# A change to a kernel

A Trainium2 kernel in raw Bass. Each change is traced through the code before it is run; then its result is given, and at the end why.

## The inputs

The reference program's inputs, by name, type and shape:

~~~text
x: float32 [4, 1024, 256]
ctx_2048: float32 [4, 64, 512]
L0_attn_w_qkva: float32 [256, 768]
L0_attn_gamma: float32 [256]
L0_xattn_Wq: float32 [256, 1024]
L0_xattn_Wkv: float32 [512, 2048]
L0_xattn_null_kv: float32 [2, 64]
L0_xattn_Wout: float32 [1024, 256]
L0_xattn_ln_scale: float32 [256]
L0_xattn_ln_bias: float32 [256]
L0_ffn_w_gate: float32 [1024, 256]
L0_ffn_w_up: float32 [1024, 256]
L0_ffn_w_down: float32 [256, 1024]
~~~

## The kernel

This version passes the check below. Parts that the changes do not touch are left out, as marked.

~~~python
from contextlib import ExitStack
import concourse.bass as bass
from concourse import mybir
F32 = mybir.dt.float32
F32R = mybir.dt.float32r
BF16 = mybir.dt.bfloat16
I16 = mybir.dt.int16
ALU = mybir.AluOpType
ACT = mybir.ActivationFunctionType
AX = mybir.AxisListType
P = 128
MAGIC = 12582912.0
QMAX = 127.0
CLIP = 1e-5
def decoder_layer(nc, x, ctx_in, w_qkva, gamma, Wq, Wkv, null_kv, Wout, ln_scale, ln_bias,
                  w_gate, w_up, w_down, out):
    B, N, D = x.shape
    MK, CTX = ctx_in.shape[1:]
    INNER = Wq.shape[1]
    DH = null_kv.shape[1]
    H = INNER // DH
    FI = w_gate.shape[0]
    T = B * N // P
    TB = N // P
    KD = D // P
    GT = 4
    GN = GT * P
    NG = T // GT
    HC = INNER // P
    J = MK + 1
    BANKS_S = 4
    HB = H // BANKS_S
    CC = CTX // P
    FC = FI // P
    BM = B * MK
# ... lines 36 to 38 left out
    with ExitStack() as stack:
        def sbuf(name, shape, dt=F32):
            return stack.enter_context(nc.sbuf_tensor(name, shape, dt))
        def sem(name):
            return stack.enter_context(nc.semaphore(name))
        psum = stack.enter_context(nc.psum_tensor("psum", [P, 8, 512], F32))
        def bank(b, n=512):
            return psum[:, b, 0:n]
        def banks(b, n):
            return psum[:, b:b + n, :]
        xs = sbuf("xs", [P, T, D])
        VW = sbuf("VW", [P, B, HC, D])
        NP = 5 * H
# ... lines 52 to 59 left out
        expo = sbuf("expo", [P, 2 * GT])
        wscale = sbuf("wscale", [P, 3])
        rstd2 = sbuf("rstd2", [P, T])
        nmr2 = sbuf("nmr2", [P, T])
# ... lines 64 to 72 left out
        nmr1 = sbuf("nmr1", [P, 2, GT])
        st2 = sbuf("st2", [P, GT, 6])
        mv2 = sbuf("mv2", [P, GT, 2])
        ve2 = sbuf("ve2", [P, GT])
        nk_bc = sbuf("nk_bc", [P, DH])
        mnull = sbuf("mnull", [P, KD, H])
        nv = sbuf("nv", [P, 1])
        absum = sbuf("absum", [P, 3])
        wrecip = sbuf("wrecip", [P, 3])
        mx = sbuf("mx", [P, 2, H // 2])
        den = sbuf("den", [P, H])
        rden = sbuf("rden", [P, 2, H])
        st3 = sbuf("st3", [P, 6])
        mv3 = sbuf("mv3", [P, 2, 2])
        sc3 = sbuf("sc3", [P, 2, 3])
        st4 = sbuf("st4", [P, 2, 6])
        mv4 = sbuf("mv4", [P, 2, 2])
        sc4 = sbuf("sc4", [P, 2, 3])
        amax = sbuf("amax", [P, 2, 2])
        qs = sbuf("qs", [P, 2, 2])
        qr = sbuf("qr", [P, 2, 2])
        zw = sbuf("zw", [P, 2, 2])
        hw = sbuf("hw", [P, 4])
        with ExitStack() as early:
            region_w = early.enter_context(nc.sbuf_tensor("region_w", [P, KD * B * H * J], F32))
            region_a = early.enter_context(nc.sbuf_tensor("region_a", [P, GT * D + 4 * KD * GN], F32))
            w1hi = early.enter_context(nc.sbuf_tensor("w1hi", [P, KD, 3 * D], F32R))
            w1lo = early.enter_context(nc.sbuf_tensor("w1lo", [P, KD, 3 * D], F32R))
            xT1hi = early.enter_context(nc.sbuf_tensor("xT1hi", [P, 2, KD, GN], F32R))
            xT1lo = early.enter_context(nc.sbuf_tensor("xT1lo", [P, 2, KD, GN], F32R))
            region_b = early.enter_context(nc.sbuf_tensor("region_b", [P, 2048 + 9216], F32))
        Mhi = sbuf("Mhi", [P, KD, B, H * J], F32R)
        Mlo = sbuf("Mlo", [P, KD, B, H * J], F32R)
        region_c = sbuf("region_c", [P, 3968])
        xT2hi = sbuf("xT2hi", [P, 2, KD, 2 * P], F32R)
        xT2lo = sbuf("xT2lo", [P, 2, KD, 2 * P], F32R)
        region_d = sbuf("region_d", [P, 9216])
        def carve(region, spec):
            views, at = {}, 0
            for name, n in spec:
                views[name] = region[:, at:at + n]
                at += n
            assert at <= region.shape[1], (at, region.shape)
            return views
        GD = GT * D
# ... lines 118 to 123 left out
        nvsel = c["nvsel"]
        sg3 = c["sg"]
        n3 = c["n"].bitcast(BF16).rearrange("p (r d) -> p r d", r=2)
        f = carve(region_b, [("wq", KD * INNER), ("wout", HC * D), ("ctx", 2 * CTX),
# ... lines 128 to 140 left out
        WN = FI * D // P
# ... lines 142 to 248 left out
        pT0_ready = sem("pT0_ready")
        pT1_ready = sem("pT1_ready")
        out_psum = sem("out_psum")
        st3_done = sem("st3_done")
        mv3_done = sem("mv3_done")
        ve3_done = sem("ve3_done")
        rstd3_done = sem("rstd3_done")
        nmr3_done = sem("nmr3_done")
        y2_ready = sem("y2_ready")
        y2_scaled = sem("y2_scaled")
        y2_biased = sem("y2_biased")
        x2_done = sem("x2_done")
        st4_done = sem("st4_done")
        mv4_done = sem("mv4_done")
        ve4_done = sem("ve4_done")
        rstd4_done = sem("rstd4_done")
        nmr4_done = sem("nmr4_done")
        z_ready = sem("z_ready")
        zmax_done = sem("zmax_done")
        qs_done = sem("qs_done")
        qr_done = sem("qr_done")
        hw_done = sem("hw_done")
        zw_done = sem("zw_done")
        zq_done = sem("zq_done")
        n3_ready = sem("n3_ready")
        nT_ready = [sem(f"nT_ready{i}") for i in range(2)]
        gate_psum = sem("gate_psum")
        up_psum = sem("up_psum")
        silu_ready = sem("silu_ready")
        h_ready = sem("h_ready")
        hmax_done = sem("hmax_done")
        hq_done = sem("hq_done")
        nh_ready = sem("nh_ready")
        nhT_ready = [sem(f"nhT_ready{i}") for i in range(2)]
        down_psum = sem("down_psum")
        x3_done = sem("x3_done")
        stored = sem("stored")
        def positive(value):
            return not isinstance(value, int) or value > 0
        def registers(eng, *values):
            return [value if isinstance(value, int) else eng.to_reg(value) for value in values]
        def tiles(eng, step, first, lo, hi, last, unroll):
            for n in range(first, lo):
                step(n, n % unroll)
            with eng.Fori(lo // unroll, hi // unroll) as i:
                for u in range(unroll):
                    step(unroll * i + u, u)
            for n in range(hi, last):
                step(n, n % unroll)
        def exists(n, count):
            return not isinstance(n, int) or 0 <= n < count
        def upto(n, count):
            return min(n, count) if isinstance(n, int) else n
        def filling(n):
            return isinstance(n, int) and n < 1
        def late(n):
            return isinstance(n, int) and n >= T
        def hidden(n):
            return h3[1 if isinstance(n, int) and n >= T - 5 and (n - (T - 5)) % 2 == 0 else 0]
        def half(n):
            return n >> 1
        def batch(n):
            b = n >> (TB.bit_length() - 1)
            return b if isinstance(b, int) else b.with_bounds(min_val=0, max_val=B - 1)
        S1 = (-2, 2, NG - 2, NG + 1, 2)
        def steps(step):
            for n in range(-2, T + 7):
                step(n, n % 4)
        block = stack.enter_context(nc.Block())
        @block.sync
        def _(sp):
# ... lines 320 to 322 left out
            sp.dma_start(gcol[:, :], gamma.rearrange("(k p) -> p k", p=P),
                 allow_slow_non_contiguous=True) \
                .then_inc(gcol_loaded, 16)
            sp.dma_start(xs[:, GT * 1:GT * 2, :], x_t[:, GT * 1:GT * 2, :]).then_inc(x_loaded[1], 16)
# ... lines 327 to 352 left out
            sp.dma_start(lb_bc[:, :], ln_bias.rearrange("(o d) -> o d", o=1).broadcast_to([P, D])) \
                .then_inc(ln_loaded, 16)
            def stages2_3(n, u4):
                u, v = u4 % 2, 1 - u4 % 2
                if exists(n - 6, T):
                    sp.wait_ge(nh_ready, n - 5)
                    if positive(n - 7):
                        sp.wait_ge(down_psum, n - 7)
                    sp.dma_start_transpose(nhT3[u], nh3).then_inc(nhT_ready[u], 16)
                if exists(n - 3, T):
                    sp.wait_ge(n3_ready, n - 2)
                    if positive(n - 4):
                        sp.wait_ge(up_psum, n - 4)
                    sp.dma_start_transpose(nT3[:, v, :, :], n3[:, v, :]).then_inc(nT_ready[v], 16)
                if exists(n - 7, T):
                    sp.wait_ge(x3_done, n - 6)
                    sp.dma_start(out_t[:, n - 7, :], xs[:, n - 7, :]).then_inc(stored, 16)
# ... lines 370 to 372 left out
        def _(pool):
# ... lines 374 to 384 left out
            def rounded(i):
                pool.wait_ge(wrecip_done, 1)
                pool.tensor_scalar(raw[i], raw[i], wrecip[:, i:i + 1], MAGIC, ALU.mult, ALU.add) \
                    .then_inc(magic_added, 1)
                pool.wait_ge(magic_added, i + 1)
                pool.tensor_scalar(raw[i], raw[i], 1.0, -MAGIC, ALU.mult, ALU.add).then_inc(round_done, 1)
            def stage1(g, u):
                if exists(g + 2, NG):
# ... lines 393 to 406 left out
            pool.wait_ge(ln_loaded, 32)
            def stages2_3(n, u4):
                u, v = u4 % 2, 1 - u4 % 2
                if exists(n - 1, T):
                    pool.wait_ge(y2_ready, n)
                    pool.tensor_tensor(y2[:, v, :], y2[:, v, :], ls_bc[:, :], ALU.mult).then_inc(y2_scaled, 1)
                    pool.wait_ge(y2_scaled, n)
                    pool.tensor_tensor(y2[:, v, :], y2[:, v, :], lb_bc[:, :], ALU.add).then_inc(y2_biased, 1)
# ... lines 415 to 434 left out
                if exists(n - 2, T):
# ... lines 436 to 438 left out
                    if positive(free):
                        pool.wait_ge(z_ready, free)
                    pool.tensor_scalar(sc4[:, u, 0:1], mv4[:, u, 1:2], 1e-5, None, ALU.add).then_inc(ve4_done, 1)
                    pool.wait_ge(ve4_done, n - 1)
                    pool.tensor_tensor(sc4[:, u, 1:2], sc4[:, u, 0:1], expo[:, 0:1], ALU.pow).then_inc(rstd4_done, 1)
# ... lines 444 to 448 left out
                if exists(n, T):
                    count, = registers(pool, n + 1)
                    pool.wait_ge(consts_set, 2)
                    pool.wait_ge(mv3_done, count)
                    pool.tensor_scalar(sc3[:, u, 0:1], mv3[:, u, 1:2], 1e-6, None, ALU.add).then_inc(ve3_done, 1)
                    pool.wait_ge(ve3_done, n + 1)
                    pool.tensor_tensor(sc3[:, u, 1:2], sc3[:, u, 0:1], expo[:, 0:1], ALU.pow).then_inc(rstd3_done, 1)
                    count, = registers(pool, n + 1)
                    pool.wait_ge(consts_set, 2)
                    pool.wait_ge(rstd3_done, count)
                    pool.tensor_scalar(sc3[:, u, 2:3], mv3[:, u, 0:1], sc3[:, u, 1:2], -1.0, ALU.mult, ALU.mult) \
                        .then_inc(nmr3_done, 1)
                if exists(n - 3, T):
                    count, = registers(pool, n - 2)
                    pool.wait_ge(consts_set, 2)
                    pool.wait_ge(qr_done, count)
                    pool.tensor_scalar(z3[:, v, :], z3[:, v, :], qr[:, v, 1:2], MAGIC, ALU.mult, ALU.add) \
                        .then_inc(zq_done, 1)
                    pool.wait_ge(zq_done, n - 2)
                    if positive(n - 4):
                        pool.wait_ge(nT_ready[v], 16 * ((n - 3) // 2))
                    pool.tensor_scalar(n3[:, v, :], z3[:, v, :], 1.0, -MAGIC, ALU.mult, ALU.add) \
                        .then_inc(n3_ready, 1)
            steps(stages2_3)
        @block.scalar
        def _(act):
            act.preload_act_table(ACT.Sigmoid)
            def stage1(g, u):
                v = 1 - u
# ... lines 478 to 489 left out
                if exists(g + 2, NG):
# ... lines 491 to 493 left out
                    for t in range(GT):
                        act.activation(xn1[u][:, t, :], xs[:, (g + 2) * GT + t, :], ACT.Identity,
                                       bias=nmr1[:, u, t:t + 1], scale=r1[:, u, t:t + 1]).then_inc(xn1_done, 1)
                if isinstance(g, int) and g == NG - 1:
                    act.wait_ge(ctxT_psum, 1)
# ... lines 499 to 502 left out
            for k in range(KD):
                act.activation(w1hi[:, k, :], w1[:, k, :], ACT.Copy, scale=gcol[:, k:k + 1]).then_inc(w1_hi, 1)
            tiles(act, stage1, *S1)
            act.preload_act_table(ACT.Exp)
            act.wait_ge(wT_psum, 1)
            act.activation(wgT[:, :, :].rearrange("p k n -> p (k n)"),
                           banks(2, 2).rearrange("p b n -> p (b n)").bitcast(BF16), ACT.Copy).then_inc(wgT_ready, 1)
            act.wait_ge(wqT_psum, 1)
            act.activation(wqT[:, 0:HC // 2, :].rearrange("p c n -> p (c n)"),
                           banks(2, 2).rearrange("p b n -> p (b n)"), ACT.Copy, scale=DH ** -0.5) \
                .then_inc(wqT0_ready, 1)
            act.wait_ge(wT_psum, 3)
            act.activation(wdT[:, :, :].rearrange("p k n -> p (k n)"),
                           banks(6, 2).rearrange("p b n -> p (b n)").bitcast(BF16), ACT.Copy).then_inc(wdT_ready, 1)
            def put_bd_upper(i):
                act.wait_ge(fT_psum, i + 1)
                act.wait_ge(bd_zero, 1)
                if positive(i - 1):
                    act.wait_ge(fold_psum, i - 1)
                act.activation(bd[0:DH, i % 2, :, 0, :],
                               psum[0:DH, i % 2, 0:BM].rearrange("p (b j) -> p b j", b=B), ACT.Copy) \
                    .then_inc(bd_upper, 1)
            def put_fold_odd(i):
                act.wait_ge(fold_psum, i + 1)
                pair = i % HC
                src = bank(3 + 2 * (i % 2))
                if i < HC:
                    dst = Mhi[:, 1, :, 2 * pair * J:(2 * pair + 2) * J].rearrange("p b (h j) -> p b h j", h=2)
                    act.activation(dst[:, :, :, 0:MK], src.rearrange("p (b h j) -> p b h j", b=B, h=2),
                                   ACT.Copy).then_inc(fold_odd, 1)
                else:
                    act.activation(VW[:, 2:4, pair, :], src.rearrange("p (b n) -> p b n", b=2), ACT.Copy) \
                        .then_inc(fold_odd, 1)
            def norm2(n, slot):
                act.activation(xn2[:, slot, :], xs[:, n, :], ACT.Identity, bias=nmr2[:, bass.ds(n, 1)],
                               scale=rstd2[:, bass.ds(n, 1)]).then_inc(xn2_ready, 1)
            def norm2_pair(q, r):
                if positive(q - 1):
                    act.wait_ge(xT2_psum, q - 1)
                norm2(2 * q, 2 * r)
                norm2(2 * q + 1, 2 * r + 1)
            def xT2_pair(q, r):
                act.wait_ge(xT2_psum, q + 1)
                if positive(4 * q - 4):
                    act.wait_ge(sim_psum, 4 * q - 4)
                act.activation(xT2hi[:, r, :, :], bank(6).rearrange("p (k n) -> p k n", k=KD), ACT.Copy) \
                    .then_inc(xT2_ready, 1)
            def norm_out(n, v):
                act.wait_ge(nmr3_done, n)
                if positive(n - 2):
                    act.wait_ge(x2_done, n - 2)
                act.activation(y2[:, v, :], bank(7, D), ACT.Identity, bias=sc3[:, v, 2:3],
                               scale=sc3[:, v, 1:2]).then_inc(y2_ready, 1)
            def silu_gate(n, v):
                act.wait_ge(gate_psum, n - 4)
                act.wait_ge(zw_done, n - 4)
                if positive(n - 5):
                    act.wait_ge(h_ready, n - 5)
                act.activation(sg3, banks(0, 2).rearrange("p b n -> p (b n)"), ACT.Silu,
                               scale=zw[:, v, 0:1]).then_inc(silu_ready, 1)
            def norm3(n, v):
                act.wait_ge(nmr4_done, n - 2)
                if positive(n - 4):
                    act.wait_ge(n3_ready, n - 4)
                act.activation(z3[:, v, :], xs[:, n - 3, :], ACT.Identity, bias=sc4[:, v, 2:3],
                               scale=sc4[:, v, 1:2]).then_inc(z_ready, 1)
            put_bd_upper(0)
            for i in range(2 * HC):
                if i + 1 < 2 * HC:
                    put_bd_upper(i + 1)
                put_fold_odd(i)
                if i == HC + 1:
                    act.wait_ge(vwn_psum, 1)
                    act.activation(VWnull[:, :], psum[0:NP, 7, 0:D], ACT.Copy).then_inc(vwn_hi, 1)
                    act.wait_ge(nmr2_done, NG)
                if i in (HC + 1, HC + 4):
                    norm2_pair((i - HC) // 3, (i - HC) // 3)
                if i == HC + 1:
                    act.wait_ge(mnull_put, KD)
                if i in (HC + 3, HC + 6):
                    xT2_pair((i - HC) // 3 - 1, (i - HC) // 3 - 1)
            def stages2_3(n, u4):
                u, v = u4 % 2, 1 - u4 % 2
                even = u4 % 2 == 0 and exists(n, T - 4)
                if not late(n) and exists(n - 1, T):
                    norm_out(n, v)
                if not late(n) and exists(n - 3, T):
                    norm3(n, v)
                if exists(n, T):
                    act.wait_ge(pT0_psum, n + 1)
                    if positive(n):
                        act.wait_ge(out_psum, n)
                    act.activation(pT[:, 0:HC // 2, :], bank(4).rearrange("p (c n) -> p c n", n=P), ACT.Copy) \
                        .then_inc(pT0_ready, 1)
                    act.wait_ge(pTn_psum, n + 1)
                    act.activation(pTn[:, :], psum[0:NP, 7, D:D + P], ACT.Copy).then_inc(pTn_hi, 1)
                    act.wait_ge(pT1_psum, n + 1)
                    act.activation(pT[:, HC // 2:HC, :], bank(5).rearrange("p (c n) -> p c n", n=P), ACT.Copy) \
                        .then_inc(pT1_ready, 1)
                if late(n) and exists(n - 5, T):
                    silu_gate(n, v)
                if exists(n - 6, T):
                    act.wait_ge(qr_done, n - 3)
                    if positive(n - 6):
                        act.wait_ge(nh_ready, n - 6)
                    act.activation(nq3, hidden(n - 6), ACT.Copy, scale=qr[:, u, 0:1]).then_inc(hq_done, 1)
                if not late(n) and exists(n - 5, T):
                    silu_gate(n, v)
                if even:
                    act.wait_ge(xT2_psum, half(n) + 1)
                    norm2(n + 4, 2 * (u4 // 2))
                    norm2(n + 5, 2 * (u4 // 2) + 1)
                if late(n) and exists(n - 1, T):
                    norm_out(n, v)
                if late(n) and exists(n - 3, T):
                    norm3(n, v)
                if even:
                    xT2_pair(half(n) + 2, u4 // 2)
                if exists(n + 2, T):
                    act.wait_ge(sim_sub, 2 * (n + 2) + 2)
                    act.activation(e2[:, u, :], e2[:, u, :], ACT.Exp).then_inc(exp_done, 1)
            steps(stages2_3)
        @block.vector
        def _(dve):
            def absum_of(i):
                dve.wait_ge(ffn_loaded[i], 16)
                dve.tensor_reduce(absum[:, i:i + 1], raw[i], AX.X, ALU.add, apply_absolute_value=True) \
                    .then_inc(absum_done, 1)
            def ternary(i):
                dve.wait_ge(round_done, i + 1)
                dve.tensor_scalar(tern[i], raw[i], 1.0, -1.0, ALU.min, ALU.max).then_inc(tern_ready, 1)
            def xT1_lesser(g, slot):
                dve.wait_ge(xT1_hi, g + 1)
                dve.tensor_tensor(xT1lo[:, slot, :, :], banks(0, 2), xT1hi[:, slot, :, :].bitcast(F32),
                                  ALU.subtract).then_inc(xT1_ready, 1)
            def stage1(g, u):
                v = 1 - u
                if exists(g + 2, NG):
                    dve.wait_ge(x_loaded[min(g + 2, 3) if isinstance(g, int) else 3], 16)
                    for t in range(GT):
                        dve.bn_stats(st1[:, t, :], xs[:, (g + 2) * GT + t, :]).then_inc(st1_done, 1)
# ... lines 644 to 648 left out
                    dve.wait_ge(mv1_done, GT * (g + 3))
                    dve.tensor_scalar(pw_in[:, 0:GT], mv1[:, :, 1], 1e-5, None, ALU.add).then_inc(pw_in_set, 1)
                    dve.tensor_scalar(pw_in[:, GT:2 * GT], mv1[:, :, 1], 0.0, None, ALU.max) \
                        .then_inc(pw_in_set, 1)
                if isinstance(g, int) and g == -1:
# ... lines 654 to 659 left out
                if exists(g - 1, NG):
# ... lines 661 to 670 left out
                    dve.wait_ge(mv2_done, GT * g)
                    dve.tensor_scalar(ve2[:, :], mv2[:, :, 1], 1e-5, None, ALU.add).then_inc(ve2_done, 1)
                if exists(g + 2, NG):
                    dve.wait_ge(pw_done, g + 3)
                    dve.scalar_tensor_tensor(out=nrm[:, 0, :], in0=pw_out[:, 0:GT], scalar=D ** 0.5,
                                             in1=pw_out[:, GT:2 * GT], op0=ALU.mult, op1=ALU.mult) \
                        .then_inc(nrm_done, 1)
                    dve.wait_ge(nrm_done, 3 * (g + 2) + 1)
                    dve.tensor_scalar(nrm[:, 1, :], nrm[:, 0, :], 1e-12, None, ALU.max).then_inc(nrm_done, 1)
                    dve.wait_ge(nrm_done, 3 * (g + 2) + 2)
                    dve.reciprocal(nrm[:, 2, :], nrm[:, 1, :]).then_inc(nrm_done, 1)
                    dve.wait_ge(nrm_done, 3 * (g + 2) + 3)
                    if positive(GT * (g + 1)):
                        dve.wait_ge(xn1_done, GT * (g + 1))
                    dve.scalar_tensor_tensor(out=r1[:, u, :], in0=pw_out[:, 0:GT], scalar=D ** 0.5,
                                             in1=nrm[:, 2, :], op0=ALU.mult, op1=ALU.mult) \
                        .then_inc(r1_done, 1)
                    dve.wait_ge(r1_done, g + 3)
                    dve.scalar_tensor_tensor(out=nmr1[:, u, :], in0=mv1[:, :, 0], scalar=-1.0, in1=r1[:, u, :],
                                             op0=ALU.mult, op1=ALU.mult).then_inc(nmr1_done, 1)
                if isinstance(g, int) and g == -2:
                    for k in range(KD):
                        dve.wait_ge(w1_hi, k + 1)
                        dve.scalar_tensor_tensor(out=w1lo[:, k, :], in0=w1[:, k, :], scalar=gcol[:, k:k + 1],
                                                 in1=w1hi[:, k, :].bitcast(F32), op0=ALU.mult,
                                                 op1=ALU.subtract).then_inc(w1_split, 1)
                if isinstance(g, int) and g == 0:
# ... lines 698 to 708 left out
                if exists(g, NG):
# ... lines 710 to 713 left out
                    for k in range(KD):
                        dve.tensor_tensor_scan(out=hid[:, u, k, :], data0=hid[:, u, k, :], data1=bank(4 + k),
                                               initial=hid[:, v, k, GN - 1:GN] if u == 1 else 0.0,
                                               op0=ALU.mult, op1=ALU.add).then_inc(hid_done, 1)
                if exists(g + 1, NG) and not (isinstance(g, int) and g == -1):
                    xT1_lesser(g + 1, v)
# ... lines 720 to 738 left out
                if isinstance(g, int) and g == 1:
# ... lines 740 to 742 left out
                    dve.wait_ge(wscale_done, 1)
                    dve.reciprocal(wrecip[:, :], wscale[:, :]).then_inc(wrecip_done, 1)
            tiles(dve, stage1, *S1)
            def null_key(k):
                heads = wq_raw[:, k, :].rearrange("p (h d) -> p h d", d=DH)
                dve.wait_ge(null_loaded, 48)
                dve.tensor_tensor(heads, heads, nk_bc[:, :].unsqueeze(1).broadcast_to([P, H, DH]), ALU.mult) \
                    .then_inc(nkwq_done, 1)
                dve.wait_ge(nkwq_done, k + 1)
                dve.tensor_reduce(mnull[:, k, :], heads, AX.X, ALU.add).then_inc(mnull_done, 1)
                dve.wait_ge(mnull_done, k + 1)
                null = mnull[:, k, :].unsqueeze(1).broadcast_to([P, B, H])
                hi = Mhi[:, k, :, :].rearrange("p b (h j) -> p b h j", j=J)[:, :, :, MK]
                lo = Mlo[:, k, :, :].rearrange("p b (h j) -> p b h j", j=J)[:, :, :, MK]
                dve.tensor_scalar(hi, null, DH ** -0.5, None, ALU.mult).then_inc(mnull_hi, 1)
                dve.wait_ge(mnull_hi, k + 1)
                dve.scalar_tensor_tensor(out=lo, in0=null, scalar=DH ** -0.5, in1=hi.bitcast(F32), op0=ALU.mult,
                                         op1=ALU.subtract).then_inc(mnull_put, 1)
            def null_values():
                dve.wait_ge(nvsel_zero, 1)
                for pair in range(HC):
                    for j in range(2):
                        rows = slice(j * DH, (j + 1) * DH)
                        column = nvsel[rows, :].rearrange("p (c m h) -> p c m h", c=HC, h=H)[:, pair, 0::2, 2 * pair + j]
                        dve.tensor_copy(column, nv[rows, :].broadcast_to([DH, 3])).then_inc(nv_set, 1)
            def put_bd_lower(i):
                dve.wait_ge(fT_psum, i + 1)
                dve.wait_ge(bd_zero, 1)
                if positive(i - 1):
                    dve.wait_ge(fold_psum, i - 1)
                dve.tensor_copy(bd[DH:P, i % 2, :, 1, :],
                                psum[DH:P, i % 2, 0:BM].rearrange("p (b j) -> p b j", b=B)) \
                    .then_inc(bd_lower, 1)
            def put_fold_even(i):
# ... lines 777 to 779 left out
                if i < HC:
# ... lines 781 to 787 left out
                    dve.tensor_tensor(lo[1], src[1], hi[1].bitcast(F32), ALU.subtract).then_inc(fold_odd_lo, 1)
                else:
                    dve.tensor_copy(VW[:, 0:2, pair, :], src[0].rearrange("p (b n) -> p b n", b=2)) \
                        .then_inc(fold_even, 1)
            def xT2_lesser(q, r):
                dve.wait_ge(xT2_ready, q + 1)
                dve.tensor_tensor(xT2lo[:, r, :, :], bank(6).rearrange("p (k n) -> p k n", k=KD), xT2hi[:, r, :, :].bitcast(F32),
                                  ALU.subtract).then_inc(xT2_lo_ready, 1)
            put_bd_lower(0)
            for i in range(2 * HC):
# ... lines 798 to 808 left out
                if i in (HC + 4, HC + 7):
                    xT2_lesser((i - HC - 4) // 3, (i - HC - 4) // 3)
            def softmax_half(n, hh, u):
                scores = banks(2 * hh, 2)[:, :, 0:HB * J].rearrange("p b (h j) -> p b h j", j=J)
                dve.wait_ge(sim_psum, 2 * n + hh + 1)
                if hh == 0:
                    if positive(2 * n - 2):
                        dve.wait_ge(p_ready, 2 * n - 2)
                dve.tensor_reduce(mx[:, hh, :].rearrange("p (b h) -> p b h", h=HB), scores, AX.X, ALU.max) \
                    .then_inc(max_done, 1)
                dve.wait_ge(max_done, 2 * n + hh + 1)
                dve.tensor_tensor(
                    e2[:, u, hh * 2 * HB * J:(hh + 1) * 2 * HB * J].rearrange("p (b h j) -> p b h j", b=2, j=J),
                    scores,
                    mx[:, hh, :].rearrange("p (b h) -> p b h", h=HB).unsqueeze(3).broadcast_to([P, 2, HB, J]),
                    ALU.subtract).then_inc(sim_sub, 1)
            def exp_sum(n, slot):
                dve.wait_ge(exp_done, n + 1)
                dve.tensor_reduce(den[:, :], e2[:, slot, :].rearrange("p (h j) -> p h j", j=J), AX.X, ALU.add) \
                    .then_inc(den_done, 1)
            def exp_sum_reciprocal(n, slot):
                dve.wait_ge(den_done, n + 1)
                dve.reciprocal(rden[:, slot, :], den[:, :]).then_inc(rden_done, 1)
            def hidden_layer(n, v):
                dve.wait_ge(up_psum, n - 4)
                dve.wait_ge(zw_done, n - 4)
                dve.wait_ge(silu_ready, n - 4)
                if late(n):
                    dve.wait_ge(hq_done, n - 6)
                    dve.wait_ge(p_ready, 2 * T)
                elif positive(n - 5):
                    dve.wait_ge(hq_done, n - 5)
                dve.scalar_tensor_tensor(out=hidden(n - 5), in0=banks(2, 2).rearrange("p b n -> p (b n)"),
                                         scalar=zw[:, v, 1:2], in1=sg3, op0=ALU.mult, op1=ALU.mult) \
                    .then_inc(h_ready, 1)
            def residual(n):
                dve.wait_ge(hw_done, n + 1)
                dve.wait_ge(down_psum, n + 1)
                dve.scalar_tensor_tensor(out=xs[:, n, :], in0=bank(5, D), scalar=hw[:, n % 4:n % 4 + 1],
                                         in1=xs[:, n, :], op0=ALU.mult, op1=ALU.add) \
                    .then_inc(x3_done, 1)
            def stages2_3(n, u4):
                u, v = u4 % 2, 1 - u4 % 2
                head = isinstance(n, int) and n < 0
                if u == 1 and exists(n, T - 3):
                    xT2_lesser(half(n) + 2, u4 // 2)
                if exists(n + 2, T):
                    softmax_half(n + 2, 0, u)
                if head and exists(n + 1, T):
                    exp_sum(n + 1, v)
                    exp_sum_reciprocal(n + 1, v)
                if exists(n + 2, T) and not filling(n):
                    softmax_half(n + 2, 1, u)
                if exists(n, T):
                    dve.wait_ge(pTn_hi, n + 1)
                    lo = pTn[2 * H:3 * H, :]
                    dve.tensor_tensor(lo, psum[2 * H:3 * H, 7, D:D + P], lo.bitcast(F32), ALU.subtract) \
                        .then_inc(pTn_ready, 1)
                if filling(n):
                    softmax_half(n + 2, 1, u)
                if late(n) and exists(n - 5, T):
                    hidden_layer(n, v)
                if late(n):
                    residual(n - 7)
                if not head and exists(n + 1, T):
                    exp_sum(n + 1, v)
                if exists(n - 2, T):
                    count, free = registers(dve, n - 1, n - 3)
                    dve.wait_ge(consts_set, 2)
                    dve.wait_ge(x2_done, count)
                    if positive(free):
                        dve.wait_ge(nmr4_done, free)
                    dve.bn_stats(st4[:, u, :], xs[:, n - 2, :]).then_inc(st4_done, 1)
                if not head and exists(n + 1, T):
                    exp_sum_reciprocal(n + 1, v)
                if exists(n - 2, T):
                    count, = registers(dve, n - 1)
                    dve.wait_ge(consts_set, 2)
                    dve.wait_ge(st4_done, count)
                    dve.bn_aggr(mv4[:, u, :], st4[:, u, :]).then_inc(mv4_done, 1)
                if not late(n) and exists(n - 5, T):
                    hidden_layer(n, v)
                if exists(n - 3, T):
                    dve.wait_ge(z_ready, n - 2)
                    dve.tensor_reduce(amax[:, v, 1:2], z3[:, v, :], AX.X, ALU.max, apply_absolute_value=True) \
                        .then_inc(zmax_done, 1)
                if exists(n - 5, T):
                    dve.wait_ge(h_ready, n - 4)
                    dve.tensor_reduce(amax[:, v, 0:1], hidden(n - 5), AX.X, ALU.max, apply_absolute_value=True) \
                        .then_inc(hmax_done, 1)
                if exists(n, T):
                    count, = registers(dve, n + 1)
                    dve.wait_ge(consts_set, 2)
                    dve.wait_ge(out_psum, count)
                    dve.bn_stats(st3[:, :], bank(7, D)).then_inc(st3_done, 1)
                if exists(n, T):
                    count, = registers(dve, n + 1)
                    dve.wait_ge(consts_set, 2)
                    dve.wait_ge(st3_done, count)
                    dve.bn_aggr(mv3[:, u, :], st3[:, :]).then_inc(mv3_done, 1)
                if exists(n - 3, T) or exists(n - 5, T):
                    both = slice(0 if exists(n - 5, T) else 1, 2 if exists(n - 3, T) else 1)
                    dve.wait_ge(zmax_done, upto(n - 2, T))
                    if exists(n - 5, T):
                        dve.wait_ge(hmax_done, n - 4)
                    dve.tensor_scalar(qs[:, v, both], amax[:, v, both], CLIP, 1.0 / QMAX, ALU.max, ALU.mult) \
                        .then_inc(qs_done, 1)
                    dve.wait_ge(qs_done, n - 2)
                    dve.reciprocal(qr[:, v, both], qs[:, v, both]).then_inc(qr_done, 1)
                if exists(n - 3, T):
                    dve.tensor_scalar(zw[:, v, :], wscale[:, 0:2], qs[:, v, 1:2], None, ALU.mult) \
                        .then_inc(zw_done, 1)
                if exists(n - 5, T):
                    dve.tensor_scalar(hw[:, (n - 5) % 4:(n - 5) % 4 + 1], qs[:, v, 0:1], wscale[:, 2:3], None, ALU.mult) \
                        .then_inc(hw_done, 1)
                if exists(n - 7, T) and not late(n):
                    residual(n - 7)
            steps(stages2_3)
        @block.tensor
        def _(pe):
            def group(dst, terms):
                for i, (lhsT, rhs) in enumerate(terms):
                    mm = pe.matmul(dst, lhsT, rhs, start=i == 0, stop=i == len(terms) - 1)
                return mm
            pe.wait_ge(ident_set, 4)
            pe.wait_ge(consts_set, 3)
            def stage1(g, u):
                v = 1 - u
                def project(part, k, b):
                    at = part * D + k * P
                    terms = [(w[:, kk, at:at + P], xT[:, u, kk, :])
                             for w, xT in ((w1hi, xT1hi), (w1lo, xT1hi), (w1hi, xT1lo)) for kk in range(KD)]
                    for i, (lhsT, rhs) in enumerate(terms):
                        if i == 2 * KD:
                            pe.wait_ge(xT1_ready, g + 1)
                        mm = pe.matmul(bank(b), lhsT, rhs, start=i == 0, stop=i == len(terms) - 1)
                    return mm
# ... lines 946 to 994 left out
            def weight_T(i):
                pe.wait_ge(tern_ready, i + 1)
                outer, inner = (FI // P, KD) if i < 2 else (KD, FC)
                for k in range(inner):
                    for o in range(outer):
                        at = (k * outer + o) * P
                        dst = bank(2 + 2 * i + at // 1024).bitcast(BF16)[:, at % 1024:at % 1024 + P]
                        mm = pe.transpose(dst, tern[i][:, (o * inner + k) * P:(o * inner + k + 1) * P], ident16[:, :])
                mm.then_inc(wT_psum, 1)
            def wq_T(part):
                for c_ in range(part * HC // 2, (part + 1) * HC // 2):
                    for k in range(KD):
                        mm = pe.transpose(psum[:, 2 + c_ // 2, (c_ % 2) * D + k * P:(c_ % 2) * D + (k + 1) * P],
                                          wq_raw[:, k, c_ * P:(c_ + 1) * P], ident[:, :])
                mm.then_inc(wqT_psum, 1)
            def kv_T(i):
                pe.wait_ge(ctxT_ready, 1)
                pe.wait_ge(wk_loaded if i < HC else wv_loaded, 16)
                if positive(i - 1):
                    pe.wait_ge(bd_upper, i - 1)
                if positive(i - 1):
                    pe.wait_ge(bd_lower, i - 1)
                w, pair = (wk if i < HC else wv), i % HC
                group(bank(i % 2, BM), [(w[:, k, pair * P:(pair + 1) * P], ctxT[:, k, :]) for k in range(CC)]) \
                    .then_inc(fT_psum, 1)
# ... lines 1020 to 1041 left out
            def pair_T(q, r):
                pe.wait_ge(xn2_ready, 2 * q + 2)
                if positive(q):
                    pe.wait_ge(xT2_lo_ready, q)
                for k in range(KD):
                    for t in range(2):
                        mm = pe.transpose(psum[:, 6, k * 2 * P + t * P:k * 2 * P + (t + 1) * P],
                                          xn2[:, 2 * r + t, k * P:(k + 1) * P], ident[:, :])
                mm.then_inc(xT2_psum, 1)
# ... lines 1051 to 1062 left out
            for i in range(2 * HC):
# ... lines 1064 to 1072 left out
                if i in (HC + 2, HC + 5):
                    pair_T((i - HC) // 3, (i - HC) // 3)
            def scores_half(n, hh, u4, q, b):
                pe.wait_ge(xT2_lo_ready, q + 1)
                if positive(2 * n - 1 + hh):
                    pe.wait_ge(sim_sub, 2 * n - 1 + hh)
                if positive(n - 7):
                    pe.wait_ge((silu_ready, h_ready)[hh], n - 7)
                for g in (2 * hh, 2 * hh + 1):
                    mm = group(bank(g, HB * J),
                               [(xT[:, (u4 // 2) % 2, k, (u4 % 2) * P:(u4 % 2 + 1) * P],
                                 m[:, k, b, g * HB * J:(g + 1) * HB * J])
                                for k in range(KD) for xT, m in ((xT2hi, Mhi), (xT2hi, Mlo), (xT2lo, Mhi))])
                mm.then_inc(sim_psum, 1)
# ... lines 1087 to 1091 left out
            def gate_up(n, slot):
                pe.wait_ge(nT_ready[slot], 16 * ((n - 5) // 2 + 1))
                pe.wait_ge(sim_sub, upto(2 * n + 5, 2 * T))
                if positive(n - 5):
                    pe.wait_ge(silu_ready, n - 5)
                for j in range(2):
                    mm = group(bank(j), [(nT3[:, slot, k, :], wgT[:, k, j * 512:(j + 1) * 512]) for k in range(KD)])
                mm.then_inc(gate_psum, 1)
                pe.wait_ge(sim_sub, upto(2 * n + 6, 2 * T))
                if positive(n - 5):
                    pe.wait_ge(h_ready, n - 5)
                for j in range(2):
                    mm = group(bank(2 + j), [(nT3[:, slot, k, :], wuT[:, k, j * 512:(j + 1) * 512]) for k in range(KD)])
                mm.then_inc(up_psum, 1)
            def stages2_3(n, u4):
                u, v = u4 % 2, 1 - u4 % 2
                if exists(n + 2, T):
                    scores_half(n + 2, 0, (u4 + 2) % 4, half(n + 2 - u), batch(n + 2))
                    if not filling(n):
                        scores_half(n + 2, 1, (u4 + 2) % 4, half(n + 2 - u), batch(n + 2))
                elif not late(n):
                    gate_up(n, v)
                if exists(n, T):
                    pe.wait_ge(p_ready, 2 * n + 2)
                    if positive(n):
                        pe.wait_ge(pT0_ready, n)
                    for i in range(HC // 2):
                        mm = pe.transpose(psum[:, 4, i * P:(i + 1) * P], p2[:, u, i * P:(i + 1) * P], ident[:, :])
                    mm.then_inc(pT0_psum, 1)
                    if positive(n):
                        pe.wait_ge(pT1_ready, n)
                    if positive(n - 7):
                        pe.wait_ge(x3_done, n - 7)
                    for i in range(HC // 2):
                        at = (HC // 2 + i) * P
                        mm = pe.transpose(psum[:, 5, i * P:(i + 1) * P], p2[:, u, at:at + P], ident[:, :])
                    mm.then_inc(pT1_psum, 1)
                    if positive(n):
                        pe.wait_ge(y2_ready, n)
                    pe.transpose(psum[0:NP, 7, D:D + P], p2[:, u, H * MK:], ident[:, :]).then_inc(pTn_psum, 1)
                if filling(n):
                    scores_half(n + 2, 1, (u4 + 2) % 4, half(n + 2 - u), batch(n + 2))
                if exists(n + 2, T) and exists(n - 5, T):
                    gate_up(n, v)
                if exists(n, T):
                    pe.wait_ge(pTn_ready, n + 1)
                    pe.wait_ge(pT0_ready, n + 1)
                    for pair in range(HC // 2):
                        pe.matmul(bank(7, D), pT[:, pair, :], VW[:, batch(n), pair, :], start=pair == 0, stop=False)
                if exists(n, T):
                    pe.wait_ge(pT1_ready, n + 1)
                    for pair in range(HC // 2, HC):
                        pe.matmul(bank(7, D), pT[:, pair, :], VW[:, batch(n), pair, :], start=False, stop=False)
                    pe.matmul(bank(7, D), pTn[:, :], VWnull[:, :], start=False, stop=True).then_inc(out_psum, 1)
                if u == 0 and exists(n, T - 4):
                    pair_T(half(n) + 2, u4 // 2)
                if isinstance(n, int) and n >= T - 1 and exists(n - 4, T):
                    gate_up(n + 1, u)
                if exists(n - 7, T):
                    pe.wait_ge(nhT_ready[v], 16 * ((n - 7) // 2 + 1))
                    pe.wait_ge(pT1_ready, upto(n + 1, T))
                    if positive(n - 7):
                        pe.wait_ge(x3_done, n - 7)
                    group(bank(5, D), [(nhT3[v][:, k, :], wdT[:, k, :]) for k in range(FC)]) \
                        .then_inc(down_psum, 1)
            steps(stages2_3)
_INS = ['x', 'ctx_2048', 'L0_attn_w_qkva', 'L0_attn_gamma', 'L0_xattn_Wq', 'L0_xattn_Wkv', 'L0_xattn_null_kv',
        'L0_xattn_Wout', 'L0_xattn_ln_scale', 'L0_xattn_ln_bias', 'L0_ffn_w_gate', 'L0_ffn_w_up', 'L0_ffn_w_down']
def kernel(**inputs):
# ... lines 1161 to 1166 left out
    for name in _INS:
        a = _np.ascontiguousarray(inputs[name])
        arrays[f"in_{name}_dram"] = a
        args.append(nc.dram_tensor(f"in_{name}_dram", a.shape, _mybir.dt.from_np(a.dtype), kind="ExternalInput").ap())
    shape = arrays["in_x_dram"].shape
    args.append(nc.dram_tensor("out_dram", shape, _mybir.dt.float32, kind="ExternalOutput").ap())
# ... lines 1173 to 1176 left out
~~~

## The check

Each version is built for the chip and then run in the instruction-level simulator with its race detector on. The run must end, and the outputs must be finite and agree with the reference within bounds. A version can fail by a data race, a semaphore race, a deadlock, NaN or inf, wrong values, a read of memory that it has not written, or a refusal by the build. The simulator fills memory that was never written with NaN and refuses most reads of bytes that still belong to an earlier tile. The race detector takes semaphore waits and drains, with what follows from them, as order. Queue order serves between TensorE's matmuls and transposes, except in the row-tile case below; on another engine it does not order a compute instruction's write after an earlier compute instruction's read, whatever the distance. It also counts as data races, when nothing orders them, two engines on one PSUM bank and 32-partition quadrant, reads included; two matmuls from different row tiles of one tiling mode into one bank and quadrant; and two Pool instructions in which different Q7 cores both read or both write the same 16 partitions, the cores being counted from each operand's start partition. A wait on an engine's compute instruction covers its earlier compute instructions. Most reads of SBUF or PSUM bytes last written under another tensor's name are refused, padding included.

## Change 1, to the kernel above

~~~diff
--- before.py
+++ after.py
@@ -267,6 +267,8 @@
         zmax_done = sem("zmax_done")
         qs_done = sem("qs_done")
         qr_done = sem("qr_done")
+        qsh_done = sem("qsh_done")
+        qrh_done = sem("qrh_done")
         hw_done = sem("hw_done")
         zw_done = sem("zw_done")
         zq_done = sem("zq_done")
@@ -554,6 +556,7 @@
                 act.activation(y2[:, v, :], bank(7, D), ACT.Identity, bias=sc3[:, v, 2:3],
                                scale=sc3[:, v, 1:2]).then_inc(y2_ready, 1)
             def silu_gate(n, v):
+                act.preload_act_table(ACT.Silu)
                 act.wait_ge(gate_psum, n - 4)
                 act.wait_ge(zw_done, n - 4)
                 if positive(n - 5):
@@ -584,9 +587,9 @@
             def stages2_3(n, u4):
                 u, v = u4 % 2, 1 - u4 % 2
                 even = u4 % 2 == 0 and exists(n, T - 4)
-                if not late(n) and exists(n - 1, T):
+                if exists(n - 1, T):
                     norm_out(n, v)
-                if not late(n) and exists(n - 3, T):
+                if exists(n - 3, T):
                     norm3(n, v)
                 if exists(n, T):
                     act.wait_ge(pT0_psum, n + 1)
@@ -602,7 +605,10 @@
                 if late(n) and exists(n - 5, T):
                     silu_gate(n, v)
                 if exists(n - 6, T):
-                    act.wait_ge(qr_done, n - 3)
+                    if n - 1 < T:
+                        act.wait_ge(qr_done, n - 3)
+                    else:
+                        act.wait_ge(qrh_done, n - T)
                     if positive(n - 6):
                         act.wait_ge(nh_ready, n - 6)
                     act.activation(nq3, hidden(n - 6), ACT.Copy, scale=qr[:, u, 0:1]).then_inc(hq_done, 1)
@@ -612,10 +618,6 @@
                     act.wait_ge(xT2_psum, half(n) + 1)
                     norm2(n + 4, 2 * (u4 // 2))
                     norm2(n + 5, 2 * (u4 // 2) + 1)
-                if late(n) and exists(n - 1, T):
-                    norm_out(n, v)
-                if late(n) and exists(n - 3, T):
-                    norm3(n, v)
                 if even:
                     xT2_pair(half(n) + 2, u4 // 2)
                 if exists(n + 2, T):
@@ -841,6 +843,13 @@
                 dve.scalar_tensor_tensor(out=hidden(n - 5), in0=banks(2, 2).rearrange("p b n -> p (b n)"),
                                          scalar=zw[:, v, 1:2], in1=sg3, op0=ALU.mult, op1=ALU.mult) \
                     .then_inc(h_ready, 1)
+            def hidden_max(n, v):
+                dve.wait_ge(h_ready, n - 4)
+                dve.tensor_reduce(amax[:, v, 0:1], hidden(n - 5), AX.X, ALU.max, apply_absolute_value=True) \
+                    .then_inc(hmax_done, 1)
+            def hidden_weight(n, v):
+                dve.tensor_scalar(hw[:, (n - 5) % 4:(n - 5) % 4 + 1], qs[:, v, 0:1], wscale[:, 2:3], None, ALU.mult) \
+                    .then_inc(hw_done, 1)
             def residual(n):
                 dve.wait_ge(hw_done, n + 1)
                 dve.wait_ge(down_psum, n + 1)
@@ -850,8 +859,6 @@
             def stages2_3(n, u4):
                 u, v = u4 % 2, 1 - u4 % 2
                 head = isinstance(n, int) and n < 0
-                if u == 1 and exists(n, T - 3):
-                    xT2_lesser(half(n) + 2, u4 // 2)
                 if exists(n + 2, T):
                     softmax_half(n + 2, 0, u)
                 if head and exists(n + 1, T):
@@ -866,10 +873,8 @@
                         .then_inc(pTn_ready, 1)
                 if filling(n):
                     softmax_half(n + 2, 1, u)
-                if late(n) and exists(n - 5, T):
-                    hidden_layer(n, v)
-                if late(n):
-                    residual(n - 7)
+                if u == 1 and exists(n, T - 3):
+                    xT2_lesser(half(n) + 2, u4 // 2)
                 if not head and exists(n + 1, T):
                     exp_sum(n + 1, v)
                 if exists(n - 2, T):
@@ -892,10 +897,8 @@
                     dve.wait_ge(z_ready, n - 2)
                     dve.tensor_reduce(amax[:, v, 1:2], z3[:, v, :], AX.X, ALU.max, apply_absolute_value=True) \
                         .then_inc(zmax_done, 1)
-                if exists(n - 5, T):
-                    dve.wait_ge(h_ready, n - 4)
-                    dve.tensor_reduce(amax[:, v, 0:1], hidden(n - 5), AX.X, ALU.max, apply_absolute_value=True) \
-                        .then_inc(hmax_done, 1)
+                if not late(n) and exists(n - 5, T):
+                    hidden_max(n, v)
                 if exists(n, T):
                     count, = registers(dve, n + 1)
                     dve.wait_ge(consts_set, 2)
@@ -906,10 +909,10 @@
                     dve.wait_ge(consts_set, 2)
                     dve.wait_ge(st3_done, count)
                     dve.bn_aggr(mv3[:, u, :], st3[:, :]).then_inc(mv3_done, 1)
-                if exists(n - 3, T) or exists(n - 5, T):
-                    both = slice(0 if exists(n - 5, T) else 1, 2 if exists(n - 3, T) else 1)
-                    dve.wait_ge(zmax_done, upto(n - 2, T))
-                    if exists(n - 5, T):
+                if exists(n - 3, T):
+                    both = slice(0 if exists(n - 5, T) and not late(n) else 1, 2)
+                    dve.wait_ge(zmax_done, n - 2)
+                    if exists(n - 5, T) and not late(n):
                         dve.wait_ge(hmax_done, n - 4)
                     dve.tensor_scalar(qs[:, v, both], amax[:, v, both], CLIP, 1.0 / QMAX, ALU.max, ALU.mult) \
                         .then_inc(qs_done, 1)
@@ -918,9 +921,19 @@
                 if exists(n - 3, T):
                     dve.tensor_scalar(zw[:, v, :], wscale[:, 0:2], qs[:, v, 1:2], None, ALU.mult) \
                         .then_inc(zw_done, 1)
-                if exists(n - 5, T):
-                    dve.tensor_scalar(hw[:, (n - 5) % 4:(n - 5) % 4 + 1], qs[:, v, 0:1], wscale[:, 2:3], None, ALU.mult) \
-                        .then_inc(hw_done, 1)
+                if exists(n - 5, T) and not late(n):
+                    hidden_weight(n, v)
+                if late(n) and exists(n - 5, T):
+                    hidden_layer(n, v)
+                    hidden_max(n, v)
+                    dve.wait_ge(hmax_done, n - 4)
+                    dve.tensor_scalar(qs[:, v, 0:1], amax[:, v, 0:1], CLIP, 1.0 / QMAX, ALU.max, ALU.mult) \
+                        .then_inc(qsh_done, 1)
+                    dve.wait_ge(qsh_done, n - T + 1)
+                    dve.reciprocal(qr[:, v, 0:1], qs[:, v, 0:1]).then_inc(qrh_done, 1)
+                    hidden_weight(n, v)
+                if late(n):
+                    residual(n - 7)
                 if exists(n - 7, T) and not late(n):
                     residual(n - 7)
             steps(stages2_3)
~~~

### Trace

1. The diff, in order.
- Two new semaphores, `qsh_done` and `qrh_done`.
- ACT `silu_gate` gains `preload_act_table(ACT.Silu)`.
- ACT `norm_out` and `norm3` always run at the head of a step. Their late copies after `silu_gate` and the `nq3` activation go.
- The ACT wait before `nq3` becomes `qr_done >= n-3` for n-1 < T, otherwise `qrh_done >= n-T`.
- DVE gains helpers `hidden_max` (amax column 0) and `hidden_weight` (hw).
- DVE `xT2_lesser` (bank 6, xT2lo) moves behind both softmax halves and the pTn subtract.
- DVE late `hidden_layer` and `residual` leave the front of the step. The hidden maximum there becomes non-late only.
- The `qs`/`qr` block runs only for `exists(n-3, T)`, on column 1 alone when late.
- At the end of a late step come `hidden_layer`, `hidden_max`, `qs`, `qr`, `hw` on column 0, then `residual`.

2. Table preload. Does it change a result? It has no data operand and names the function that the next activation uses. Exp comes later in the step and needs its own set. The Trainium skill's page "ScalarE: Activation LUTs" says that the back end puts a load before each activation that needs one. The cost is time only.

3. `xT2_lesser` order. Is its result needed by a softmax now in front of it? At odd n it handles q = half(n)+2, raising `xT2_lo_ready` to half(n)+3. With n = 1 that is q = 2, count 3. PE at n = 1 calls `scores_half(3, ...)` with q = half(2) = 1 and waits for 2. Count 3 is first needed by scores at n = 2 (q = 2) and by `pair_T(3)`, also at n = 2. Both follow DVE step 1, so no cycle. Overwriting xT2lo slot r is held by ACT's `sim_psum >= 4*q-4` before `xT2_ready`. That closes it.

4. `qr` counts. Without late steps beyond T+2, `qr_done` after step n is n-2, from 1 at n = 3 to T at n = T+2. Pool waits n-2 for the same steps, so it is met. `qrh_done` runs over n = T..T+4 and reaches n-T+1. ACT at step n reads the scale made at DVE step n-1. For n = T it waits `qr_done >= T-3`, which step T-1 gives. For n = T+1 it waits `qrh_done >= 1`, given by step T, and for n = T+5 it waits 5, given by step T+4. Slots match: v(n-1) = u(n).

5. Column 0 of `qr` in late steps. Could DVE step T overwrite what ACT still reads? The ACT read at step T-1 uses u(T-1) = v(T), and `hidden_layer` waits `hq_done >= n-6 = T-6`, exactly that activation. The column-0 write follows it. Column 1 is read by Pool. DVE's wait on `z_ready >= n-2` leads through ACT's `n3_ready >= n-4` to Pool's earlier read. Both columns are held.

6. Deadlock around the moved normalisations. ACT at n = T needs `nmr3_done >= T`, `x2_done >= T-2`, `nmr4_done >= T-2` and `n3_ready >= T-4`. The statistics for nmr4 come from DVE `bn_stats`/`bn_aggr` in step T, before any wait on silu. n3 number T-4 needs `qr_done >= T-4`, from an earlier step. DVE then waits `z_ready >= T-2`, raised by `norm3(T)` ahead of `silu_gate(T)`. No loop appears in the printed lines.

7. `zw`, whose writer stayed while its reader moved. Writer, DVE step n: `dve.tensor_scalar(zw[:, v, :], wscale[:, 0:2], qs[:, v, 1:2], ...)` for tile n-3. Readers, step n: ACT `scale=zw[:, v, 0:1]` and DVE `scalar=zw[:, v, 1:2]`, both for tile n-5. Tile n-5's value was written at step n-2 in the same slot, since v has period 2. Hence both readers of step n must finish before the writer of step n.

8. Before the change, and still for n < T, `hidden_layer(n, v)` precedes the zw write and waits `silu_ready >= n-4`. That count is tile n-5's silu, so ACT's read is complete. `h_ready >= n-4` from `hidden_max` then covers the DVE read.

9. Step n = T after the change. Taking T even, v = 1. DVE runs `bn_stats`, `bn_aggr`, waits `z_ready >= T-2`, forms amax, qs and qr column 1, then writes zw[:, 1, :] for tile T-3. Only afterwards does `hidden_layer(T, 1)` run. Is ACT's `silu_gate(T, 1)` ordered before that write? It waits `zw_done >= T-4`, a lower bound already met by step T-2, and raises `silu_ready` to T-4. The largest `silu_ready` count waited for so far on DVE is T-5, in step T-1.

10. Could another wait cover it indirectly? `z_ready >= T-2` names `norm3(T)`, which now stands before `silu_gate(T)` on ACT, so it does not include the later read. The `zmax_done`, `qs_done` and `st4_done` waits are DVE's own. `hw_done` and `down_psum` in step T-1 concern older tiles. Nor does the reverse hold: ACT's `zw_done >= T-4` does not demand step T's write, which would raise the count to T-2. So ACT's read and DVE's write of zw[:, 1, 0:1] are unordered.

11. DVE's own read is worse in value. It comes after the overwrite and takes tile T-3's scale for tile T-5, with a wait on `zw_done >= T-4` that does not cover the new write. The Trainium skill's VectorE page says that its DRAIN does not make a same-engine read after a write safe. The same pattern returns at T+1 and T+2. At T+3 and T+4 zw is no longer written.

12. Remaining places. hw has four slots: step n writes (n-5)%4, residual reads (n-7)%4, two slots apart. `hidden_weight` reads qs column 0 after the `qsh_done` wait. `residual(n-7)` stays after the hidden work, as it was. These hold.

13. Weighing. The missing order on zw at n = T exists on every schedule, and the detector needs only the absence of order. Wrong scales for tiles T-5 to T-3 would follow in the output, but the race is met first. The forecast is a data race on zw between DVE's write and the readers in `silu_gate` and `hidden_layer`.

Verdict before the run: it fails with a data race (chance of passing: 3 in 100).

### Result

The version failed with a data race.

~~~text
RaceCondition: Single-core race (core 0)
WRITE(zw) without proper synchronization with prior op READ(zw) which is Activation instruction #379, but this WRITE is only synchronized with Activation instructions through #378.
Prior Instruction I-2609 : ACT Activation wait:S[h_ready]>=27 out=[dt.float32@region_c_set:[[3968, 128], [1, 1024]]] in=[dt.float32@psum_set:[[4096, 128], [1, 1024]], 0, dt.float32@zw_set+2:[[4, 128], [1, 1]], 0] func=ActivationFunctionType.Silu  update:S[silu_ready]++1
Current Instruction I-4868 : DVE TensorScalarPtr out=[dt.float32@zw_set+2:[[4, 128], [1, 2]]] in=[dt.float32@wscale_set:[[3, 128], [1, 2]], dt.float32@qs_set+3:[[4, 128], [1, 1]]] op0=AluOpType.mult reverse0=False op1=AluOpType.bypass reverse1=False apply_transpose=False is_tensor_scalar_addr=False is_scalar_tensor_tensor=False is_tensor_tensor_scan=False negate_second_output=False  update:S[zw_done]++1
~~~

## Trying a fix

Step 9 found this fault: Activation #379, waiting `h_ready >= 27`, is `silu_gate(T, 1)` with T = 32; I-4868 is step T's `zw` write, covered only through #378. The write must follow `hidden_layer` and `hidden_max`, whose `silu_ready` and `h_ready` waits cover both readers.

~~~diff
--- before.py
+++ after.py
@@ -919,7 +919,4 @@
                     dve.wait_ge(qs_done, n - 2)
                     dve.reciprocal(qr[:, v, both], qs[:, v, both]).then_inc(qr_done, 1)
-                if exists(n - 3, T):
-                    dve.tensor_scalar(zw[:, v, :], wscale[:, 0:2], qs[:, v, 1:2], None, ALU.mult) \
-                        .then_inc(zw_done, 1)
                 if exists(n - 5, T) and not late(n):
                     hidden_weight(n, v)
@@ -933,4 +930,7 @@
                     dve.reciprocal(qr[:, v, 0:1], qs[:, v, 0:1]).then_inc(qrh_done, 1)
                     hidden_weight(n, v)
+                if exists(n - 3, T):
+                    dve.tensor_scalar(zw[:, v, :], wscale[:, 0:2], qs[:, v, 1:2], None, ALU.mult) \
+                        .then_inc(zw_done, 1)
                 if late(n):
                     residual(n - 7)
~~~

In late steps the write now follows waits for `silu_ready >= n-4` and `h_ready >= n-4`, so both reads of the slot are complete. Counts stay the same: step n+1 needs only `zw_done >= n-3`, supplied in step n-1, so no new cycle arises. Column 1 of `qs` is untouched by the hidden work, and later DVE waits precede its next overwrite. The remaining risk is a second fault in left-out Pool lines or in the moved normalisations. Chance of passing: 87 in 100.

The patched version passed the check.

The pass confirms the `zw` order and brings out no further fault in the moved normalisations; the patched version was not run on a chip. The patch cures the fault: both readers finish before the slot is rewritten. It gives up the early `zw` write in late steps, which now follows `hidden_max`. More `zw` slots would be another place to mend. The non-late swap with `hidden_weight` was not tested alone.

## Why change 1 failed

A reused slot needs its readers' completion before the next write. The message applies that rule; the slot arithmetic comes from the code. Before the change, the late `hidden_layer` stood ahead of the write with its `silu_ready` wait, and `norm3` behind `silu_gate` made `z_ready` cover the Silu.

A chip would be harmed (not run): engines are ordered only by semaphores, as the Trainium skill's architecture page states. DVE's own scale read is also issued after the overwrite.

The trace in hindsight. The forecast was right, and by the real cause. Steps 9 and 10 decided it, and they hold. The counts in steps 3 to 5 recompute correctly.

Step 6 is false in placing the statistics for that `nmr4_done` count in step T: `nmr4_done` >= T-2 is tile T-3's, and DVE takes its `bn_stats` and `bn_aggr` in step T-1, ahead of that step's `hidden_layer`; step T serves tile T-2. Its finding of no loop is unharmed.

Step 12 is false in "stays after the hidden work, as it was": before the change the late `residual(n-7)` followed only `hidden_layer` and stood before the hidden maximum, `qs`, `qr` and `hw`. Its finding that `hw` slots lie two apart holds.

Step 11's second fault, DVE reading tile T-3's scale for tile T-5, is absent from the patched version, where the write follows that read. For the checker, the pass also agrees with the trace's findings on `qr`, `xT2_lesser` and the normalisation order.

To carry over. When a change moves a reader past the write of a later tile into the same buffer slot, recount the slots from the first step where the order differs. Check whether the wait for the reader's completion moved behind the write, and whether any other wait that used to imply it now names an instruction that stands ahead of the reader.
